# A change to a kernel

A Trainium2 kernel in raw Bass. Each change is traced through the code before it is run; then its result is given, and at the end why.

## The inputs

From the reference program:

~~~python
kernel_name = 'mk_seq_preln_d2_jaxref_r8_bd11f4'
~~~

The reference program's inputs, by name, type and shape:

~~~text
L0_attn_x: float32 [4, 256, 256]
L0_attn_Wqkv: float32 [256, 384]
L0_attn_bqkv: float32 [384]
L0_attn_Wout: float32 [256, 256]
L0_attn_bout: float32 [256]
L0_ffn_gate_w: float32 [32, 256]
L0_ffn_Wg: float32 [32, 256, 96]
L0_ffn_Wu: float32 [32, 256, 96]
L0_ffn_Wd: float32 [32, 96, 256]
L0_ffn_cWg: float32 [16, 256, 128]
L0_ffn_cWu: float32 [16, 256, 128]
L0_ffn_cWd: float32 [16, 128, 256]
L1_attn_w_in: float32 [256, 256]
L1_attn_b_in: float32 [256]
L1_attn_fm_in_w: float32 [1024, 256]
L1_attn_fm_conv_w: float32 [512, 4]
L1_attn_fm_conv_b: float32 [512]
L1_attn_fm_xproj_w: float32 [160, 512]
L1_attn_fm_dt_w: float32 [512, 128]
L1_attn_fm_dt_b: float32 [512]
L1_attn_fm_A_log: float32 [512, 16]
L1_attn_fm_D: float32 [512]
L1_attn_fm_out_w: float32 [256, 512]
L1_attn_bm_in_w: float32 [1024, 256]
L1_attn_bm_conv_w: float32 [512, 4]
L1_attn_bm_conv_b: float32 [512]
L1_attn_bm_xproj_w: float32 [160, 512]
L1_attn_bm_dt_w: float32 [512, 128]
L1_attn_bm_dt_b: float32 [512]
L1_attn_bm_A_log: float32 [512, 16]
L1_attn_bm_D: float32 [512]
L1_attn_bm_out_w: float32 [256, 512]
L1_attn_ln_g: float32 [256]
L1_attn_ln_b: float32 [256]
L1_attn_w_out: float32 [256, 256]
L1_attn_b_out: float32 [256]
L1_ffn_lut: float32 [16]
L1_ffn_gate_idx: int32 [688, 256]
L1_ffn_up_idx: int32 [688, 256]
L1_ffn_down_idx: int32 [256, 688]
~~~

## The kernel

This version passes the check below. Parts that the changes do not touch are left out, as marked.

~~~python
from contextlib import ExitStack
import numpy as np
import concourse.bass as bass
from concourse import mybir
ALU = mybir.AluOpType
ACT = mybir.ActivationFunctionType
AX = mybir.AxisListType
F32 = mybir.dt.float32
F32R = mybir.dt.float32r
U32 = mybir.dt.uint32
I32 = mybir.dt.int32
P = 128
D = 256
KC = D // P
NSEQ, SEQ = 4, 256
T = NSEQ * SEQ
NB = T // P
HALF = 512
NH = T // HALF
EPS = 1e-5
HEADS, GROUPS, HD = 16, 4, 16
# ... lines 22 to 25 left out
NEXP, TOPK, INTER = 32, 4, 96
# ... lines 27 to 29 left out
OVER = T * TOPK // P - 1
TILES = NEXP + OVER
BOTH = 2 * (INTER + CINTER)
SHIFT = 2 * INTER
PW = SHIFT + BOTH
PAIR_W = KC * PW + 3 * D
OVER_W = KC * BOTH + 2 * D
# ... lines 37 to 44 stand in the diff
SEGC = SEQ + 2 * PADC
SEGS = SEQ + 1
FI = 688
FB = [(m * P, min(P, FI - m * P)) for m in range((FI + P - 1) // P)]
# ... lines 49 to 55 left out
class Core:
    def __init__(self, nc, ctx):
        self.nc, self.ctx, self.used, self.at, self.size = nc, ctx, [], {}, {}
    def sem(self, name):
        self.used.append(self.nc.alloc_semaphore(name=name))
        return self.used[-1]
    def counters(self, prefix, names, by):
        found = [self.sem(prefix + n) for n in names.split()]
# ... lines 64 to 72 left out
    def sb(self, ctx, name, shape, dt=F32):
        made = ctx.enter_context(self.nc.sbuf_tensor(name, shape, dt))
        self.size[made.name] = 4 * int(np.prod(shape[1:]))
        self.at[made.name] = self.nc.sbuf_base - self.size[made.name]
        return made
    def over(self, name, shape, under, dt=F32, skip=0):
        assert skip + np.prod(shape[1:]) * 4 <= self.size[under.name] and self.size[under.name] % 32 == 0
        return self.nc.alloc_sbuf_tensor_at(name, shape, dt, offset=self.at[under.name] + skip)
# ... lines 81 to 84 left out
        return under, self.nc.alloc_sbuf_tensor_at(over, over_shape, F32R, offset=self.nc.sbuf_base - size)
# ... lines 86 to 89 left out
def constants(c, g):
    nc = c.nc
    s_set, s_const = c.sem("s_set"), c.sem("s_const")
    with nc.Block() as block:
        @block.gpsimd
        def _(e):
# ... lines 96 to 100 left out
            e.affine_select(out=g.ident[:, :], in_=g.ident[:, :], compare_op=ALU.not_equal, fill=1.0,
                            base=0, pattern=[[-1, P]], channel_multiplier=1).then_inc(s_const, 1)
            e.wait_ge(s_const, 3)
def layernorm(c, g, name, src, feat, loads=None, beside=None, xn=None, table=None):
    nc = c.nc
    sem = lambda n: c.sem(f"{name}_{n}")
    s_stat, s_aggr, s_var, s_sd, s_r, s_xn, s_tp, s_ev = map(sem, "stat aggr var sd r xn tp ev".split())
    with ExitStack() as ctx:
        stats = c.sb(ctx, name + "_stats", [P, NB, 6])
        mv = c.sb(ctx, name + "_mv", [P, NB, 2])
        sm = c.sb(ctx, name + "_sm", [P, 5, NB])
# ... lines 112 to 161 left out
def attention(c, g, wt, beside):
    nc = c.nc
    sem = c.sem
# ... lines 165 to 168 left out
    s_sc, s_pt, s_pv, s_op = c.counters("at_", "sc pt pv op", nc.tensor)
    s_mx, s_pe, s_ri, s_x = c.counters("at_", "mx pe ri x", nc.vector)
    s_ex, s_oe, s_pa = c.counters("at_", "ex oe pa", nc.scalar)
    NP = 8
    U = QB * HJ
    SCORES, NORMAL, TURN, VALUES, PROJECT, RESIDUAL = 1, 2, 4, 5, 6, 8
    with ExitStack() as ctx:
# ... lines 176 to 191 left out
        ri = c.sb(ctx, "ri", [P, U, GROUPS])
        oT = c.sb(ctx, "oT", [P, 2, HP, P])
        sps = c.ps(ctx, "sps", [P, 2, GROUPS, SEQ])
# ... lines 195 to 229 left out
        with nc.Block() as block:
# ... lines 231 to 441 left out
            def _(e):
# ... lines 443 to 468 left out
                def second_copy(n, u, s):
                    if u % 2:
                        e.wait_ge(s_pt, START + n + 1)
                        e.wait_ge(s_pv, START + n - 1)
                        e.activation(pT[:, u % 2, 1, :, :], tps[:, 1, :, :], ACT.Copy).then_inc(s_pa, 1)
                def exps(n, u, s):
                    e.wait_ge(s_mx, START + n + 1)
                    e.wait_ge(s_pt, START + n - (START - 1))
                    for gg in range(GROUPS):
                        a = e.activation(prob[:, u % NP, gg, :], sps[:, u % 2, gg, :], ACT.Exp,
                                         bias=mx[:, u, gg:gg + 1],
                                         accum_out=rs[:, u, gg:gg + 1])
                    a.then_inc(s_ex, 1)
                def heads_out(q, qb):
                    e.wait_ge(s_pv, START + (q + 1) * HJ)
                    e.wait_ge(s_op, START + q - 1)
                    e.activation(oT[:, qb, :, :].rearrange("p k t -> p (k t)"), ops[:, 0:HP * P],
                                 ACT.Copy).then_inc(s_oe, 1)
# ... lines 487 to 494 left out
                        heads_out(*at)
                all_steps(e, step)
HIGH = 3.0e38
# ... lines 498 to 520 stand in the diff
    xnw = c.sb(ctx, "xnw", [P, NB, XROW])
    mv, sm = c.sb(ctx, "ln2_mv", [P, NB, 2]), c.sb(ctx, "ln2_sm", [P, 4, NB])
    var, sd, r, q = (sm[:, i, :] for i in range(4))
    taken = (PSLOTS - 5) * PAIR_W * 4
    def temporary(name, shape, dt=F32):
        nonlocal taken
        made = c.over(name, shape, wring, dt, skip=taken)
        taken += 4 * int(np.prod(shape[1:]))
        return made
    lg, rest = (temporary(n, [P, NB, NEXP + TOPK]) for n in ("lg", "rest"))
# ... lines 531 to 540 stand in the diff
    iot, ioe, ioo = c.sb(ctx, "iot", [P, TILES + 1]), c.sb(ctx, "ioe", [P, NEXP]), c.sb(ctx, "ioo", [P, OVER])
    ioh = c.sb(ctx, "ioh", [P, 7])
    e1, e2 = c.sb(ctx, "e1c", [P, NEXP]), c.sb(ctx, "e2c", [P, NEXP])
    tokm, lastrow = c.sb(ctx, "tokm", [P, NB]), c.sb(ctx, "lastrow", [P, 1])
    ovend = c.sb(ctx, "ovend", [P, NEXP])
# ... lines 546 to 552 stand in the diff
    si = c.sb(ctx, "si", [P, 2, INTER + CINTER])
# ... lines 554 to 567 stand in the diff
    def over_free(i):
        if i >= OSLOTS:
            return NEXP + i - OSLOTS + 1
        last = (over_at(i) + OVER_W - 1) // PAIR_W
        return 2 * (last if last >= 4 else PSLOTS + last) + 2
    def weights(t):
        if t >= NEXP:
            o = over_at(t - NEXP)
            return [wring[:, o + k * BOTH:o + (k + 1) * BOTH] for k in range(KC)], o + KC * BOTH + D, o + KC * BOTH
        o, odd = t // 2 % PSLOTS * PAIR_W, t % 2
        s = o + KC * PW
        return [wring[:, o + k * PW + odd * SHIFT:o + k * PW + odd * SHIFT + BOTH] for k in range(KC)], s + (1 + odd) * D, s
# ... lines 580 to 586 left out
    def wait_rows(e, t):
        e.wait_ge(s_xg[t % XG], 16 * (t // XG + 1))
    def table_items(s):
        n, steps = LUT * LUTK, TILES - 3
# ... lines 591 to 594 left out
    with nc.Block() as block:
        @block.sync
        def _(e):
            def pair(p):
                o = p % PSLOTS * PAIR_W
                e.dma_start(wring[:, o:o + PAIR_W], dram["moe_two"][p, :, :]).then_inc(s_wp2[p % PSLOTS], 16)
# ... lines 601 to 607 stand in the diff
                e.wait_ge(s_d, 2 * (p - PSLOTS) + 2)
                pair(p)
            e.wait_ge(s_oi, 1)
            for i in range(OVER):
                e.wait_ge(s_d, over_free(i))
                which = e.value_load(ovi[0:1, i:i + 1], min_val=0, max_val=NEXP - 1)
# ... lines 614 to 625 stand in the diff
            e.activation(sd, var, ACT.Sqrt).then_inc(s_sd, 1)
            e.preload_act_table_set("exp_and_others")
            for b in range(NB // 2):
                e.wait_ge(s_tp, b + 1)
# ... lines 630 to 635 stand in the diff
            for k in range(KC):
                e.activation(off[:, k, :], mean[:, :], ACT.Identity, scale=wt.ln[:, 1, k:k + 1]).then_inc(s_of, 1)
            e.wait_ge(s_sh, 1)
            e.activation(xp[:, :, :], xp[:, :, :], ACT.Exp).then_inc(s_ex, 1)
# ... lines 640 to 645 stand in the diff
                    e.wait_ge(s_gu, t - 1)
                e.activation(xT[:, t % 2, :], xps[:, t % 2, 0:D], ACT.Copy).then_inc(s_xc, 1)
            def silu(t):
# ... lines 649 to 651 left out
                if second(t):
                    e.activation(si[:, t % 2, INTER:], gups[:, t % 2, 0:CINTER], ACT.Silu)
                    e.activation(si[:, t % 2, 0:INTER], gups[:, t % 2, BOTH - INTER:BOTH], ACT.Silu).then_inc(s_si, 1)
                else:
                    e.activation(si[:, t % 2, :], gups[:, t % 2, INTER:SHIFT + CINTER], ACT.Silu).then_inc(s_si, 1)
            def copy_a(t):
                e.wait_ge(s_ta, t + 1)
                if t >= 2:
                    e.wait_ge(s_d, t - 1)
                e.activation(aT[:, t % 2, :, :].rearrange("p k t -> p (k t)"), aps[:, t % 2, 0:2 * P],
# ... lines 662 to 670 stand in the diff
                if s < TILES:
                    silu(s)
                if 0 <= s - 1 < TILES:
                    copy_a(s - 1)
                if s + 2 < TILES:
# ... lines 676 to 679 left out
        def _(e):
# ... lines 681 to 683 left out
            e.tensor_scalar(var, mv[:, :, 1], EPS, None, ALU.add).then_inc(s_var, 1)
# ... lines 685 to 691 left out
            e.tensor_scalar(q, q, -0.5, 1.5, ALU.mult, ALU.add).then_inc(s_r, 1)
            e.wait_ge(s_r, 4)
            e.tensor_tensor(r, r, q, ALU.mult).then_inc(s_r, 1)
            e.wait_ge(s_r, 5)
# ... lines 696 to 701 stand in the diff
            e.wait_ge(s_le, 1)
            for n in range(NB):
                e.max(m8[:, n, :], lg[:, n, :]).then_inc(s_m8, 1)
            e.wait_ge(s_m8, NB)
            e.tensor_tensor(xp[:, :, :], lg[:, :, 0:NEXP], m8[:, :, TOPK:TOPK + 1].broadcast_to([P, NB, NEXP]),
                            ALU.subtract).then_inc(s_sh, 1)
            for n in range(NB):
                e.match_replace(rest[:, n, :], m8[:, n, :], lg[:, n, :], -HIGH).then_inc(s_mr, 1)
            e.wait_ge(s_mr, NB)
            e.tensor_scalar(mask[:, :, :], rest[:, :, 0:NEXP], -HIGH, None, ALU.is_equal).then_inc(s_mk, 1)
            e.wait_ge(s_ex, 1)
            e.scalar_tensor_tensor(me[:, :, :], rest[:, :, 0:NEXP], -HIGH, xp[:, :, :], ALU.is_equal,
                                   ALU.mult).then_inc(s_me, 1)
            e.wait_ge(s_me, 1)
            e.tensor_reduce(rsm[:, 0, :], me[:, :, :], AX.X, ALU.add).then_inc(s_sm, 1)
            e.wait_ge(s_sm, 1)
            e.reciprocal(rsm[:, 1, :], rsm[:, 0, :]).then_inc(s_rc, 1)
            e.wait_ge(s_rc, 1)
            e.tensor_tensor(xnw[:, :, D:D + NEXP], me[:, :, :], rsm[:, 1, :].unsqueeze(2)
# ... lines 721 to 775 stand in the diff
            e.scalar_tensor_tensor(wt.b_out[:, :], wps[:, 1, :], float(D), wt.b_out[:, :], ALU.mult,
                                   ALU.add).then_inc(s_wo, 1)
            e.tensor_tensor(cmp[:, :, :], ovend[:, :].unsqueeze(1).broadcast_to([P, OVER, NEXP]),
                            ioo[:, :].unsqueeze(2).broadcast_to([P, OVER, NEXP]), ALU.is_le).then_inc(s_ox, 1)
            e.wait_ge(s_ox, 1)
            e.tensor_reduce(ovx[:, :], cmp[:, :, :], AX.X, ALU.add).then_inc(s_ox, 1)
            e.wait_ge(s_ox, 2)
            e.tensor_scalar(ovx[:, :], ovx[:, :], float(NEXP - 1), None, ALU.min).then_inc(s_ox, 1)
            e.wait_ge(s_ox, 3)
            e.tensor_copy(ovi[:, :], ovx[:, :]).then_inc(s_oi, 1)
            e.tensor_tensor(own[:, :, :], ioe[:, :].unsqueeze(1).broadcast_to([P, OVER, NEXP]),
                            ovx[:, :].unsqueeze(2).broadcast_to([P, OVER, NEXP]), ALU.is_equal).then_inc(s_eq, 1)
# ... lines 788 to 791 left out
            def chosen(t):
# ... lines 793 to 795 left out
                if i == 0:
                    e.wait_ge(s_eq, 1)
                wait_rows(e, t)
                e.tensor_tensor(wm[:, b, :, :], xg[:, t % XG, D:].rearrange("p (a e) -> p a e", a=2),
                                own[:, i, :].unsqueeze(1).broadcast_to([P, 2, NEXP]), ALU.mult).then_inc(s_wm, 1)
                e.wait_ge(s_wm, i + 1)
                e.tensor_reduce(ws[:, b, :], wm[:, b, :, :], AX.X, ALU.add).then_inc(s_ws, 1)
            def hidden(t):
# ... lines 804 to 807 left out
                else:
                    w1, w2 = (xg[:, t % XG, D + i * NEXP + t:D + i * NEXP + t + 1] for i in range(2))
# ... lines 810 to 816 left out
                e.scalar_tensor_tensor(a[:, b, 0, 0:INTER], gups[:, b, ul:ul + INTER], w1, si[:, b, 0:INTER],
                                       ALU.mult, ALU.mult)
                e.scalar_tensor_tensor(a[:, b, 1, :], gups[:, b, us:us + CINTER], w2, si[:, b, INTER:],
                                       ALU.mult, ALU.mult).then_inc(s_a, 1)
            def equal(m):
# ... lines 822 to 825 left out
                else:
                    n = adds_to(m)
                    if n >= 3:
# ... lines 829 to 841 stand in the diff
                e.tensor_tensor(part, part, lt[:, n % 2, 0:LCH], ALU.add).then_inc(s_ad, 1)
            e.wait_ge(s_ox, 3)
            for k in range(LUTK):
                cast(k)
            e.wait_ge(s_z, 3)
            for s in range(TILES):
                if s >= NEXP:
                    chosen(s)
                hidden(s)
                for m in table_items(s):
                    equal(m)
# ... lines 853 to 863 stand in the diff
            e.memset(lg[:, :, NEXP:], HIGH).then_inc(s_pad, 1)
            e.memset(mean[:, :], 1.0 / D).then_inc(s_1d, 1)
            e.memset(ones[:, :], 1.0).then_inc(s_k1, 1)
            e.wait_ge(s_k1, 1)
            e.affine_select(out=tri[:, :], in_=ones[:, :], compare_op=ALU.is_gt, fill=0.0, base=0, pattern=[[1, P]],
                            channel_multiplier=-1).then_inc(s_k1, 1)
            e.iota(e1[:, :], [[P, NEXP]], base=1, channel_multiplier=0, **small).then_inc(s_k1, 1)
            e.iota(e2[:, :], [[-P, NEXP]], base=(NEXP - 1) * P, channel_multiplier=0, **small).then_inc(s_k1, 1)
            e.iota(ioh[:, :], [[P, 7]], base=P, channel_multiplier=0, **small).then_inc(s_k1, 1)
# ... lines 873 to 879 stand in the diff
            e.wait_ge(s_ft, NB // 2)
            e.wait_ge(s_lg, 1)
            for b in range(2):
                e.memset(a[:, b, 0, INTER:], 0.0).then_inc(s_z, 1)
            e.wait_ge(s_li, 1)
            e.wait_ge(s_xs, 16)
# ... lines 886 to 901 stand in the diff
                if s + XG < TILES:
                    gather(s + XG)
                if 0 <= s - 3:
# ... lines 905 to 907 left out
        def _(e):
            for b in range(NB // 2):
                for n in range(2 * b, 2 * b + 2):
                    e.wait_ge(s_xn, n + 1)
                    for k in range(KC):
                        o = k * 2 * P + n % 2 * P
# ... lines 914 to 924 stand in the diff
            for k in range(KC):
                e.matmul(wps[:, 0, :], mean[:, :], gw[:, k, :], start=k == 0, stop=k == KC - 1)
            e.wait_ge(s_of, KC)
# ... lines 928 to 930 left out
            e.wait_ge(s_k1, 2)
            e.wait_ge(s_mk, 1)
            e.matmul(rps[:, 0, :], tri[:, :], mask[:, 0, :], start=True, stop=False, skip_group_check=True)
            e.matmul(rps[:, 1:, :], ones[:, :], mask[:, 0, :].unsqueeze(1).broadcast_to([P, NB, NEXP]), start=True,
                     stop=False, skip_group_check=True)
            e.matmul(rps[:, 1:NB, :], tri[:, :], mask[:, 1:, :], start=False, stop=False, skip_group_check=True)
            for n in range(1, NB):
                mm = e.matmul(rps[:, n + 1:, :], ones[:, :], mask[:, n, :].unsqueeze(1).broadcast_to([P, NB - n, NEXP]),
# ... lines 939 to 949 stand in the diff
                if t >= 2:
                    e.wait_ge(s_xc, t - 1)
                for k in range(KC):
                    mm = e.transpose(xps[:, t % 2, k * P:(k + 1) * P], xg[:, t % XG, k * P:(k + 1) * P], g.ident[:, :])
                mm.then_inc(s_tx, 1)
            def gate_up(t):
# ... lines 956 to 961 left out
                for k in range(KC):
                    mm = e.matmul(gups[:, t % 2, 0:BOTH], xT[:, t % 2, k * P:(k + 1) * P], both[k], start=k == 0,
                                  stop=k == KC - 1)
                mm.then_inc(s_gu, 1)
            def turn_a(t):
# ... lines 967 to 969 left out
                for k in range(2):
                    mm = e.transpose(aps[:, t % 2, k * P:(k + 1) * P], a[:, t % 2, k, :], g.ident[:, :])
# ... lines 972 to 998 left out
BROWS, CROWS = 3, 5
# ... lines 1000 to 1054 left out
def mamba(c, g, dram, wt, ws, acc, hh, hl, xn, sc, first_weights):
    nc = c.nc
    sem = lambda n: c.sem("mb_" + n)
    by_seq = lambda ap: ap.rearrange("p (b s) -> p b s", s=SEQ)
    s_st, s_ag, s_va, s_sd, s_in1, s_xn, s_tp, s_ft = map(sem, "st ag va sd in1 xn tp ft".split())
    s_in, s_h, s_hh, s_hl, s_wp, s_wh, s_wl = map(sem, "in h hh hl wp wh wl".split())
    s_pad, s_A, s_dg, s_res, s_lh, s_ll = map(sem, "pad A dg res lh ll".split())
# ... lines 1062 to 1064 left out
    s_xb, s_bcc, s_bc, s_xl, s_lr, s_dm, s_ab, s_e1, s_ln, s_mx, s_dt, s_dtc, s_u = map(
        sem, "xb bcc bc xl lr dm ab e1 ln mx dt dtc u".split())
    s_uf, s_s0 = sem("uf"), sem("s0")
    s_rb, s_rc = ([sem(f"row_{n}{i}") for i in range(w)] for n, w in (("b", BROWS), ("c", CROWS)))
    s_da, s_ub, s_sc, s_hv, s_hp, s_av, s_ap, s_sk, s_g, s_om, s_oa = map(
# ... lines 1070 to 1072 left out
    with ExitStack() as ctx:
# ... lines 1074 to 1083 left out
        HB = NB // NH
        mv, sm = c.sb(ctx, "ln3_mv", [P, NB, 2]), c.sb(ctx, "ln3_sm", [P, 4, NB])
# ... lines 1086 to 1107 left out
        def conv_tensor(e, k, m):
# ... lines 1109 to 1111 left out
            for t in range(PADC):
# ... lines 1113 to 1115 left out
                mm = e.matmul(S1[:, :], sc.dg[:, m, t, :], raw[:, m % 2, :, o:o + SEQ], start=False, stop=t == PADC - 1,
                              skip_group_check=True)
# ... lines 1118 to 1202 left out
        def sum_tensor(e, k, d):
            e.wait_ge(s_mx, DB * k + d + 1)
            e.wait_ge(s_ln, DB * k + d + 1)
            e.matmul(DTB[d][:, :], g.ident[:, :], u[:, d, :], start=False, stop=True,
                     skip_group_check=True).then_inc(s_dt, 1)
# ... lines 1208 to 1222 left out
        def last_out_tensor(e):
# ... lines 1224 to 1228 left out
            for m in range(KC):
                for q in range(2):
                    e.matmul(LB[m][:, :], w.out[:, q, m * P:(m + 1) * P], sz[:, k % 2, q, :], start=q == 0, stop=False,
                             skip_group_check=True)
# ... lines 1233 to 1299 left out
        def newest_tap(e, k, m):
# ... lines 1301 to 1304 left out
            e.activation(by_seq(S1[:, :]), raw[:, m % 2, :, PADC:PADC + SEQ], ACT.Identity, bias=w.cvb[:, m:m + 1],
                         scale=w.cvw[:, m, PADC:DCONV]).then_inc(s_nt, 1)
# ... lines 1307 to 1311 left out
        def skip(e, pair, b):
# ... lines 1313 to 1319 left out
            e.activation(ya[b][:, :], xi[:, seg % 2, d, :], ACT.Identity,
                         scale=ws[seg // 2].Dv[:, d:d + 1]).then_inc(s_sk, 1)
# ... lines 1322 to 1327 left out
        def diagonals(e, m):
            e.wait_ge(s_c, DB)
            for t in range(PADC):
                e.activation(sc.dg[:, m, t, :], g.ident[:, :], ACT.Identity,
                             scale=ws[1].cvw[:, m, t:t + 1]).then_inc(s_dg, 1)
# ... lines 1333 to 1584 left out
        with nc.Block() as block:
# ... lines 1586 to 1839 left out
            def _(e):
                def add(n, at, done):
                    return e.matmul(ya[n % 2][:, :], g.ident[:, :], at, start=False, stop=False,
                                    skip_group_check=True).then_inc(done, 1)
# ... lines 1844 to 1914 left out
def finish(c, g, out, wt, acc, lh, ll):
    nc = c.nc
    sem = lambda n: c.sem("fo_" + n)
    s_t, s_z, s_bs, s_ag, s_va, s_ln, s_r, s_nw, s_x, s_xn, s_tp, s_hi, s_lo = map(
        sem, "t z bs ag va ln r nw x xn tp hi lo".split())
    s_g, s_u, s_si, s_a, s_ah, s_al, s_y, s_xo, s_o = map(sem, "g u si a ah al y xo o".split())
    M, HB = len(FB), NB // NH
# ... lines 1922 to 1925 left out
    with ExitStack() as ctx:
# ... lines 1927 to 1930 left out
        va, ri, qq = (c.sb(ctx, n, [P, 2, NB]) for n in ("fo_va", "fo_ri", "fo_qq"))
# ... lines 1932 to 1936 left out
        turned = [flat(p).rearrange("p (k t) -> p k t", k=KC) for p in pt]
# ... lines 1938 to 2145 left out
def build(nc, dram, out):
    with ExitStack() as ctx:
# ... lines 2148 to 2150 left out
        g.feat = c.sb(ctx, "feat", [P, KC, T])
        g.lutw = c.sb(ctx, "lutw", [P, LUTK * LCH])
        g.ident = c.sb(ctx, "ident", [P, P])
        g.iota_l = c.sb(ctx, "iota_l", [P, LUT])
# ... lines 2155 to 2161 stand in the diff
        wt.gate, wt.w_in, wt.w_out = (c.sb(ctx, n, [P, KC, w]) for n, w in
                                      (("gate", NEXP), ("w_in", D), ("w_out", D)))
        wt.b_in, wt.b_out = c.sb(ctx, "b_in", [P, KC]), c.sb(ctx, "b_out", [P, D])
        wt.ln = c.sb(ctx, "ln_gb", [P, 2, KC])
        s_x = [c.kept(f"x_in{q}") for q in range(NB // 2)]
        g.stats = c.sb(ctx, "x_stats", [P, NB, 6])
        wt.at_in, wt.late_in, wt.zero_in = c.kept("at_in"), c.kept("late_in"), c.kept("zero_in")
        at = ctx.enter_context(ExitStack())
        wt.wq, wt.wkv = (c.sb(at, n, [P, KC, w]) for n, w in (("wq", D), ("wkv", 2 * KV)))
        wt.wout = c.sb(at, "wout", [P, HJ // 2, D])
        wt.bq, wt.bkv, wt.bout = (c.sb(at, n, [P, w]) for n, w in (("bq", KC), ("bkv", 1), ("bout", D)))
# ... lines 2173 to 2175 left out
        def first_loads():
# ... lines 2177 to 2182 left out
            e.dma_start(wt.bout[:, :], dram["bout"].broadcast_to([P, D])).then_inc(s, 16)
            wt.at_n = 6 * 16
        def later_loads():
            e, s = nc.sync, wt.late_in
            e.dma_start(wt.gate[:, :, :], chunks("gate_wT")).then_inc(s, 16)
            e.dma_start(wt.w_in[:, :, :], chunks("w_inT")).then_inc(s, 16)
            e.dma_start(wt.b_in[:, :], dram["b_in"]).then_inc(s, 16)
            e.dma_start(wt.w_out[:, :, :], chunks("w_outT")).then_inc(s, 16)
            e.dma_start(wt.b_out[:, :], dram["b_out"].broadcast_to([P, D])).then_inc(s, 16)
            e.dma_start(wt.ln[:, 0, :], dram["ln_g"]).then_inc(s, 16)
# ... lines 2193 to 2203 stand in the diff
        at.close()
        with ExitStack() as moe:
            g.lut_f = c.sb(moe, "lut_f", [P, LUTK * LCH])
            experts(c, g, dram, wt, moe)
        c.recycle()
        acc = c.sb(ctx, "acc", [P, KC, T])
        place_of_table = c.sb(ctx, "lut_hl", [P, 2 * LUTW])
        lh, ll = (c.over(n, [P, LUTW], place_of_table, F32R, skip=4 * i * LUTW) for i, n in enumerate(("lut_h", "lut_l")))
        with ExitStack() as mm:
# ... lines 2213 to 2219 left out
            def in_place(name, shape, dt=F32):
                nonlocal at
                at += 4 * int(np.prod(shape[1:]))
                return c.over(name, shape, place_of_table, dt, skip=at - 4 * int(np.prod(shape[1:])))
# ... lines 2224 to 2236 left out
            sc.zero = c.sb(mm, "zero", [P, NHS])
# ... lines 2238 to 2247 left out
def kernel(**inputs):
# ... lines 2249 to 2258 left out
    lg, lu, sg, su = (by_feature(f["L0_ffn_" + n]) for n in ("Wg", "Wu", "cWg", "cWu"))
# ... lines 2260 to 2268 left out
    gate, up = f["L1_ffn_gate_idx"], f["L1_ffn_up_idx"]
# ... lines 2270 to 2294 left out
    dram = {k[3:]: nc.dram_tensor(k, v.shape, mybir.dt.from_np(v.dtype), kind="ExternalInput").ap()
            for k, v in arrays.items()}
# ... lines 2297 to 2300 left out
~~~

## The check

Each version is built for the chip and then run in the instruction-level simulator with its race detector on. The run must end, and the outputs must be finite and agree with the reference within bounds. A version can fail by a data race, a semaphore race, a deadlock, NaN or inf, wrong values, a read of memory that it has not written, or a refusal by the build. The simulator fills memory that was never written with NaN and refuses most reads of bytes that still belong to an earlier tile. The race detector takes semaphore waits and drains, with what follows from them, as order. Queue order serves between TensorE's matmuls and transposes, except in the row-tile case below; on another engine it does not order a compute instruction's write after an earlier compute instruction's read, whatever the distance. It also counts as data races, when nothing orders them, two engines on one PSUM bank and 32-partition quadrant, reads included; two matmuls from different row tiles of one tiling mode into one bank and quadrant; and two Pool instructions in which different Q7 cores both read or both write the same 16 partitions, the cores being counted from each operand's start partition. A wait on an engine's compute instruction covers its earlier compute instructions. Most reads of SBUF or PSUM bytes last written under another tensor's name are refused, padding included.

## Change 1, to the kernel above

~~~diff
--- before.py
+++ after.py
@@ -37,8 +37,9 @@
 PSLOTS, OSLOTS = 12, 16
 XROW = D + 2 * NEXP
 ROWS = T + P
-NACC = 4
+YB = 4
 LUTK = 5
+BY_ACT = 0
 DI, DS, DCONV, DTR = 512, 16, 4, 128
 DB = DI // P
 PADC = DCONV - 1
@@ -498,23 +499,23 @@
 def experts(c, g, dram, wt, ctx):
     nc, sem = c.nc, c.sem
     s_aggr, s_var, s_sd, s_r, s_xn, s_tp, s_ft = map(sem, [f"ln2_{n}" for n in "aggr var sd r xn tp ft".split()])
-    s_lg, s_pad, s_le, s_m8, s_mr, s_mk, s_sh, s_ex, s_me, s_sm, s_rc, s_cw, s_rk = map(
-        sem, [f"rt_{n}" for n in "lg pad le m8 mr mk sh ex me sm rc cw rk".split()])
+    s_lt, s_lT, s_lg, s_pad, s_le, s_m8, s_mr, s_mk, s_sh, s_ex, s_me, s_sm, s_rc, s_cw, s_rk = map(
+        sem, [f"rt_{n}" for n in "lt lT lg pad le m8 mr mk sh ex me sm rc cw rk".split()])
     s_1d, s_gw, s_of, s_wp, s_wo, s_k1, s_cc = map(sem, [f"rt_{n}" for n in "1d gw of wp wo k1 cc".split()])
-    s_ct, s_nf, s_ov, s_dd, s_t1, s_t2, s_key, s_v8, s_ln, s_tl, s_va = map(
-        sem, [f"sl_{n}" for n in "ct nf ov dd t1 t2 key v8 ln tl va".split()])
-    s_av, s_bv, s_ls, s_li, s_ox, s_oi, s_eq = map(sem, [f"sl_{n}" for n in "av bv ls li ox oi eq".split()])
+    s_sl, s_va = sem("sl_steps"), sem("sl_va")
+    s_av, s_ap, s_bv, s_ls, s_ts, s_ri, s_li, s_ox, s_oi, s_eq = map(sem, [f"sl_{n}" for n in "av ap bv ls ts ri li ox oi eq".split()])
     s_xs = sem("xs_out")
     s_wp2 = [sem(f"ex_wp{i}") for i in range(PSLOTS)]
     s_wo2 = [sem(f"ex_wo{i}") for i in range(OSLOTS)]
     XG = 6
     s_xg = [sem(f"ex_xg{i}") for i in range(XG)]
-    s_sc = [sem(f"ex_sc{i}") for i in range(NACC)]
-    s_ld = [sem(f"ex_ld{i}") for i in range(NACC)]
+    s_sc = [sem(f"ex_sc{i}") for i in range(YB)]
+    s_ld = [sem(f"ex_ld{i}") for i in range(NH * TOPK)]
+    HB = NB // NH
     s_z, lut_in, s_lf = sem("ex_z"), sem("ex_lut_in"), sem("ex_lf")
     s_tx, s_xc, s_gu, s_si, s_wm, s_ws, s_a, s_ta, s_ac, s_d, s_yc, s_yx = map(
         sem, [f"ex_{n}" for n in "tx xc gu si wm ws a ta ac d yc yx".split()])
-    s_eqt, s_ad = map(sem, [f"lut_{n}" for n in "eq ad".split()])
+    s_eqt, s_leq, s_ad = sem("sl_eqt"), sem("lut_eq"), sem("lut_ad")
     wring = c.sb(ctx, "wring", [P, PSLOTS * PAIR_W])
     lt = c.sb(ctx, "lt", [P, 4, LCH + 3])
     lut_i = g.lut_f.bitcast(I32)
@@ -531,10 +532,14 @@
     m8, v8 = temporary("m8", [P, NB, 8]), temporary("v8", [P, NB, 8])
     xp, me, mask, t1, t2, e1m, key = (temporary(n, [P, NB, NEXP]) for n in ("xp", "me", "mask", "t1", "t2", "e1m", "key"))
     rsm = temporary("rsm", [P, 2, NB])
-    lane, tl, va = (temporary(n, [P, NB, TOPK]) for n in ("lane", "tl", "va"))
+    lT = c.over("lgT", [NEXP, T], lt)
+    lane, lneg, tl = (temporary(n, [P, NB, TOPK]) for n in ("lane", "lneg", "tl"))
     slot = temporary("slot", [P, NB, TOPK], I32)
     place_of = temporary("place_of", [P, NB, TOPK, P], F32R)
     tile_of = temporary("tile_of", [P, NB, TOPK, TILES + 1], F32R)
+    plane = temporary("plane", [P, TOPK, TILES + 1])
+    far, tsum, spare = (temporary(n, [P, TILES + 1]) for n in ("far", "tsum", "spare"))
+    apart = c.over("apart", [P, TOPK, P], lt, skip=4 * T)
     cnt = temporary("cnt", [P, NEXP, 7])
     nfl, ovb, dd = (temporary(n, [P, NEXP]) for n in ("nfl", "ovb", "dd"))
     tri, ones, iop = (c.sb(ctx, n, [P, P]) for n in ("tri", "ones", "iop"))
@@ -546,7 +551,8 @@
     ovx, ovi = c.sb(ctx, "ovx", [P, OVER]), c.sb(ctx, "ovi", [P, OVER], I32)
     own = c.sb(ctx, "own", [P, OVER, NEXP])
     cmp = c.over("cmp", [P, OVER, NEXP], lt)
-    li = c.sb(ctx, "li", [P, TILES + 1], I32)
+    li, ri = (c.sb(ctx, n, [P, TILES + 1], I32) for n in ("li", "yi"))
+    iod = c.sb(ctx, "iod", [P, TOPK + TILES + 1])
     gw, mean, off = c.sb(ctx, "gw", [P, KC, D]), c.sb(ctx, "mean", [P, P]), c.sb(ctx, "off", [P, KC, P])
     xg = c.sb(ctx, "xg", [P, XG, XROW])
     xT = c.sb(ctx, "xT", [P, 2, D])
@@ -554,14 +560,15 @@
     wm, ws = c.sb(ctx, "wm", [P, 2, 2, NEXP]), c.sb(ctx, "wsc", [P, 2, 2])
     a = c.over("a", [P, 2, 2, P], g.feat)
     aT = c.over("aT", [P, 2, 2, P], g.feat, skip=4 * 512)
-    y = c.over("y", [P, NACC, D], g.feat, skip=4 * 1024)
-    ysum = c.over("ysum", [P, NACC, NB, D], wring, skip=4 * 8 * PAIR_W)
+    y = c.over("y", [P, YB, D], g.feat, skip=4 * 1024)
+    ysum = c.over("ysum", [P, TOPK, NB, D], wring, skip=4 * 8 * PAIR_W)
     xps, gups, aps, yps = (c.ps(ctx, n, [P, 2, HALF]) for n in ("xps", "gups", "aps", "yps"))
+    ltps = aps[0:NEXP, :, :]
     lps = xps[:, 0, 0:NB * NEXP].rearrange("p (n e) -> p n e", n=NB)
     rps = xps[:, 1, 0:(NB + 1) * NEXP].rearrange("p (n e) -> p n e", e=NEXP)
     wps = yps[:, 0, :].rearrange("p (a d) -> p a d", a=2)
-    sps = yps[:, 1, 0:TILES + 1]
-    turned = [gups[:, 0, :], gups[:, 1, :], aps[:, 0, :], aps[:, 1, :]]
+    sps = yps[:, 1, 0:TOPK * (TILES + 1)].rearrange("p (j t) -> p j t", j=TOPK)
+    turned = [gups[:, 0, :], gups[:, 1, :], yps[:, 0, :], yps[:, 1, :]]
     def over_at(i):
         k = i % OSLOTS
         return 4 * PAIR_W + k * OVER_W if k < 11 else (k - 11) * OVER_W
@@ -601,7 +608,8 @@
             for p in range(PSLOTS - 5):
                 pair(p)
             e.dma_start(lut_i[:, 0:LUTW], dram["lut_idx"]).then_inc(lut_in, 16)
-            e.wait_ge(s_li, 1)
+            e.wait_ge(s_ri, 1)
+            e.wait_ge(s_tx, 2)
             for p in range(PSLOTS - 5, PSLOTS):
                 pair(p)
             for p in range(PSLOTS, NPAIR):
@@ -614,12 +622,12 @@
                 o = over_at(i)
                 e.dma_start(wring[:, o:o + OVER_W], dram["moe_own"][bass.ds(which, 1), :, :]
                             .rearrange("a p n -> (a p) n")).then_inc(s_wo2[i % OSLOTS], 16)
-            for i in range(TILES - NACC, TILES):
-                k = i % NACC
-                e.wait_ge(s_d, TILES)
-                e.wait_ge(s_sc[k], 16 * (i // NACC + 1))
-                e.dma_start(ysum[:, k, :, :], dram["sums"][k][0:T, :].rearrange("(n p) d -> p n d", p=P)
-                            ).then_inc(s_ld[k], 16)
+            for i in range(TILES - YB, TILES):
+                e.wait_ge(s_sc[i % YB], 16 * (i // YB + 1))
+            for h in range(NH):
+                for j in range(TOPK):
+                    e.dma_start(ysum[:, j, h * HB:(h + 1) * HB, :], dram["ys"][j * ROWS + h * HALF:j * ROWS + (h + 1) * HALF, :]
+                                .rearrange("(n p) d -> p n d", p=P)).then_inc(s_ld[h * TOPK + j], 16)
         @block.scalar
         def _(e):
             e.wait_ge(s_var, 1)
@@ -630,6 +638,8 @@
                 e.activation(g.feat[:, :, 2 * b * P:(2 * b + 2) * P], turned[b].rearrange("p (k t) -> p k t", k=KC),
                              ACT.Copy).then_inc(s_ft, 1)
             e.wait_ge(wt.late_in, wt.late_n)
+            e.wait_ge(s_lt, 1)
+            e.activation(lT[:, 0:HALF], ltps[:, 0, :], ACT.Copy).then_inc(s_lT, 1)
             for k in range(KC):
                 e.activation(gw[:, k, :], wt.w_out[:, k, :], ACT.Identity, scale=wt.ln[:, 0, k:k + 1]).then_inc(s_gw, 1)
             e.wait_ge(s_1d, 1)
@@ -640,6 +650,16 @@
             e.preload_act_table_set("silu_and_others")
             e.wait_ge(s_cw, 2)
             e.dma_start(dram["xs"][0:T, :].rearrange("(n p) d -> p n d", p=P), xnw[:, :, :]).then_inc(s_xs, 16)
+            e.wait_ge(s_k1, 12)
+            e.wait_ge(s_va, 1)
+            for i, n in enumerate(range(NB - BY_ACT, NB)):
+                if i:
+                    e.wait_ge(s_ap, 2 * TOPK * i)
+                for j in range(TOPK):
+                    e.activation(apart[:, j, :], iop[:, :], ACT.Abs, bias=lneg[:, n, j:j + 1]).then_inc(s_ap, 1)
+                e.wait_ge(s_ap, 2 * TOPK * i + TOPK)
+                for j in range(TOPK):
+                    e.activation(place_of[:, n, j, :], apart[:, j, :], ACT.Relu, bias=1.0, scale=-1.0).then_inc(s_ap, 1)
             def copy_x(t):
                 e.wait_ge(s_tx, t + 1)
                 if t >= 2:
@@ -662,9 +682,9 @@
                              ACT.Copy).then_inc(s_ac, 1)
             def copy_y(t):
                 e.wait_ge(s_d, t + 1)
-                if t >= NACC:
-                    e.wait_ge(s_sc[t % NACC], 16 * (t // NACC))
-                e.activation(y[:, t % NACC, :], yps[:, t % 2, 0:D], ACT.Copy).then_inc(s_yc, 1)
+                if t >= YB:
+                    e.wait_ge(s_sc[t % YB], 16 * (t // YB))
+                e.activation(y[:, t % YB, :], yps[:, t % 2, 0:D], ACT.Copy).then_inc(s_yc, 1)
             copy_x(0)
             copy_x(1)
             for s in range(TILES + 2):
@@ -696,6 +716,8 @@
             for n in range(NB):
                 e.tensor_scalar(xnw[:, n, 0:D], g.x[:, n, :], mv[:, n, 0:1], r[:, n:n + 1],
                                 ALU.subtract, ALU.mult).then_inc(s_xn, 1)
+            e.wait_ge(s_lt, 2)
+            e.tensor_copy(lT[:, HALF:], ltps[:, 1, :]).then_inc(s_lT, 1)
             e.wait_ge(s_lg, 1)
             e.wait_ge(s_pad, 1)
             e.tensor_copy(lg[:, :, 0:NEXP], lps).then_inc(s_le, 1)
@@ -721,55 +743,72 @@
                             .broadcast_to([P, NB, NEXP]), ALU.mult).then_inc(s_cw, 1)
             e.wait_ge(s_cw, 1)
             e.tensor_scalar(xnw[:, :, D + NEXP:], xnw[:, :, D:D + NEXP], SMALL, None, ALU.mult).then_inc(s_cw, 1)
-            e.wait_ge(s_k1, 11)
+            e.wait_ge(s_k1, 12)
             e.wait_ge(s_mk, 1)
             e.tensor_tensor(e1m[:, :, :], mask[:, :, :], e1[:, :].unsqueeze(1).broadcast_to([P, NB, NEXP]),
                             ALU.mult).then_inc(s_cc, 1)
             e.wait_ge(s_rk, 1)
             e.tensor_tensor(cnt[:, :, :], rps[:, NB, :].unsqueeze(2).broadcast_to([P, NEXP, 7]),
-                            ioh[:, :].unsqueeze(1).broadcast_to([P, NEXP, 7]), ALU.is_gt).then_inc(s_ct, 1)
-            e.wait_ge(s_ct, 1)
-            e.tensor_reduce(nfl[:, :], cnt[:, :, :], AX.X, ALU.add).then_inc(s_nf, 1)
-            e.wait_ge(s_nf, 1)
-            e.tensor_tensor_scan(ovend[:, :], ones[:, 0:NEXP], nfl[:, :], 0.0, ALU.mult, ALU.add).then_inc(s_ov, 1)
-            e.wait_ge(s_ov, 1)
-            e.tensor_tensor(ovb[:, :], ovend[:, :], nfl[:, :], ALU.subtract).then_inc(s_ov, 1)
-            e.wait_ge(s_ov, 2)
-            e.scalar_tensor_tensor(dd[:, :], ovb[:, :], float(P), e2[:, :], ALU.mult, ALU.add).then_inc(s_dd, 1)
-            e.wait_ge(s_dd, 1)
+                            ioh[:, :].unsqueeze(1).broadcast_to([P, NEXP, 7]), ALU.is_gt).then_inc(s_sl, 1)
+            e.wait_ge(s_sl, 1)
+            e.tensor_reduce(nfl[:, :], cnt[:, :, :], AX.X, ALU.add).then_inc(s_sl, 1)
+            e.wait_ge(s_sl, 2)
+            e.tensor_tensor_scan(ovend[:, :], ones[:, 0:NEXP], nfl[:, :], 0.0, ALU.mult, ALU.add).then_inc(s_sl, 1)
+            e.wait_ge(s_sl, 3)
+            e.tensor_tensor(ovb[:, :], ovend[:, :], nfl[:, :], ALU.subtract).then_inc(s_sl, 1)
+            e.wait_ge(s_sl, 4)
+            e.scalar_tensor_tensor(dd[:, :], ovb[:, :], float(P), e2[:, :], ALU.mult, ALU.add).then_inc(s_sl, 1)
+            e.wait_ge(s_sl, 5)
             e.scalar_tensor_tensor(t1[:, :, :], rps[:, 0:NB, :], float(P), dd[:, :].unsqueeze(1)
-                                   .broadcast_to([P, NB, NEXP]), ALU.is_ge, ALU.mult).then_inc(s_t1, 1)
-            e.wait_ge(s_t1, 1)
-            e.tensor_tensor(t1[:, :, :], rps[:, 0:NB, :], t1[:, :, :], ALU.add).then_inc(s_t1, 1)
-            e.wait_ge(s_t1, 2)
-            e.tensor_tensor(t2[:, :, :], t1[:, :, :], mask[:, :, :], ALU.mult).then_inc(s_t2, 1)
-            e.wait_ge(s_t2, 1)
+                                   .broadcast_to([P, NB, NEXP]), ALU.is_ge, ALU.mult).then_inc(s_sl, 1)
+            e.wait_ge(s_sl, 6)
+            e.tensor_tensor(t1[:, :, :], rps[:, 0:NB, :], t1[:, :, :], ALU.add).then_inc(s_sl, 1)
+            e.wait_ge(s_sl, 7)
+            e.tensor_tensor(t2[:, :, :], t1[:, :, :], mask[:, :, :], ALU.mult).then_inc(s_sl, 1)
+            e.wait_ge(s_sl, 8)
             e.wait_ge(s_cc, 1)
-            e.tensor_tensor(key[:, :, :], t2[:, :, :], e1m[:, :, :], ALU.add).then_inc(s_key, 1)
-            e.wait_ge(s_key, 1)
+            e.tensor_tensor(key[:, :, :], t2[:, :, :], e1m[:, :, :], ALU.add).then_inc(s_sl, 1)
+            e.wait_ge(s_sl, 9)
             for n in range(NB):
-                e.max(v8[:, n, :], key[:, n, :]).then_inc(s_v8, 1)
-            e.wait_ge(s_v8, NB)
-            e.tensor_scalar(slot[:, :, :], v8[:, :, 0:TOPK], 1.0, None, ALU.subtract).then_inc(s_ln, 1)
-            e.wait_ge(s_ln, 1)
-            e.tensor_scalar(slot[:, :, :], slot[:, :, :], P - 1, None, ALU.bitwise_and).then_inc(s_ln, 1)
-            e.wait_ge(s_ln, 2)
-            e.tensor_copy(lane[:, :, :], slot[:, :, :]).then_inc(s_ln, 1)
-            e.wait_ge(s_ln, 3)
+                e.max(v8[:, n, :], key[:, n, :]).then_inc(s_sl, 1)
+            e.wait_ge(s_sl, 17)
+            e.tensor_scalar(slot[:, :, :], v8[:, :, 0:TOPK], 1.0, None, ALU.subtract).then_inc(s_sl, 1)
+            e.wait_ge(s_sl, 18)
+            e.tensor_scalar(slot[:, :, :], slot[:, :, :], P - 1, None, ALU.bitwise_and).then_inc(s_sl, 1)
+            e.wait_ge(s_sl, 19)
+            e.tensor_copy(lane[:, :, :], slot[:, :, :]).then_inc(s_sl, 1)
+            e.wait_ge(s_sl, 20)
             e.scalar_tensor_tensor(tl[:, :, :], v8[:, :, 0:TOPK], 1.0, lane[:, :, :], ALU.subtract,
-                                   ALU.subtract).then_inc(s_tl, 1)
-            e.tensor_tensor(va[:, :, :], tokm[:, :].unsqueeze(2).broadcast_to([P, NB, TOPK]), lane[:, :, :],
-                            ALU.subtract).then_inc(s_va, 1)
-            e.wait_ge(s_tl, 1)
-            e.wait_ge(s_va, 1)
+                                   ALU.subtract).then_inc(s_sl, 1)
+            e.tensor_scalar(lneg[:, :, :], lane[:, :, :], -1.0, None, ALU.mult).then_inc(s_va, 1)
+            e.wait_ge(s_sl, 21)
             for n in range(NB):
-                e.tensor_tensor(place_of[:, n, :, :], iop[:, :].unsqueeze(1).broadcast_to([P, TOPK, P]),
-                                lane[:, n, :].unsqueeze(2).broadcast_to([P, TOPK, P]), ALU.is_equal).then_inc(s_av, 1)
-                for j in range(TOPK):
-                    e.tensor_scalar(tile_of[:, n, j, :], iot[:, :], tl[:, n, j:j + 1], va[:, n, j:j + 1],
-                                    ALU.is_equal, ALU.mult).then_inc(s_bv, 1)
+                if n < NB - BY_ACT:
+                    e.tensor_tensor(place_of[:, n, :, :], iop[:, :].unsqueeze(1).broadcast_to([P, TOPK, P]),
+                                    lane[:, n, :].unsqueeze(2).broadcast_to([P, TOPK, P]), ALU.is_equal).then_inc(s_av, 1)
+                wide = [P, TOPK, TILES + 1]
+                e.tensor_tensor(tile_of[:, n, :, :], iot[:, :].unsqueeze(1).broadcast_to(wide),
+                                tl[:, n, :].unsqueeze(2).broadcast_to(wide), ALU.is_equal).then_inc(s_eqt, 1)
+                e.wait_ge(s_eqt, n + 1)
+                e.tensor_scalar(tile_of[:, n, :, :], tile_of[:, n, :, :].bitcast(F32), tokm[:, n:n + 1], None,
+                                ALU.mult).then_inc(s_bv, 1)
             e.wait_ge(s_ls, 1)
-            e.tensor_scalar(li[:, :], sps, lastrow[:, 0:1], None, ALU.add).then_inc(s_li, 1)
+            e.tensor_reduce(tsum[:, :], sps.rearrange("p j t -> p t j"), AX.X, ALU.add).then_inc(s_ts, 1)
+            e.tensor_scalar(plane[:, :, :], sps, 0.0, None, ALU.is_lt).then_inc(s_ts, 1)
+            e.wait_ge(s_ts, 1)
+            e.tensor_scalar(far[:, :], tsum[:, :], 0.0, lastrow[:, 0:1], ALU.is_equal, ALU.mult).then_inc(s_ts, 1)
+            e.wait_ge(s_ts, 3)
+            e.scalar_tensor_tensor(li[:, :], tsum[:, :], float(T), far[:, :], ALU.add, ALU.add).then_inc(s_li, 1)
+            e.tensor_tensor(plane[:, :, :], plane[:, :, :], iod[:, 0:TOPK].unsqueeze(2).broadcast_to([P, TOPK, TILES + 1]),
+                            ALU.mult).then_inc(s_ts, 1)
+            e.scalar_tensor_tensor(spare[:, :], tsum[:, :], 0.0, iod[:, TOPK:], ALU.is_equal, ALU.mult).then_inc(s_ts, 1)
+            e.wait_ge(s_ts, 4)
+            e.wait_ge(s_li, 1)
+            e.tensor_reduce(far[:, :], plane[:, :, :].rearrange("p j t -> p t j"), AX.X, ALU.add).then_inc(s_ts, 1)
+            e.wait_ge(s_ts, 6)
+            e.tensor_tensor(far[:, :], far[:, :], spare[:, :], ALU.add).then_inc(s_ts, 1)
+            e.wait_ge(s_ts, 7)
+            e.tensor_tensor(ri[:, :], far[:, :], li[:, :], ALU.add).then_inc(s_ri, 1)
             e.wait_ge(s_wp, 1)
             e.tensor_tensor(wt.w_out[:, :, :], gw[:, :, :], wps[:, 0:1, :].broadcast_to([P, KC, D]),
                             ALU.subtract).then_inc(s_wo, 1)
@@ -829,13 +868,13 @@
                         e.wait_ge(s_ad, n - 2)
                     to = lt[:, n % 2, 0:LCH]
                 e.tensor_scalar(to, g.lut_f[:, k * LCH:(k + 1) * LCH], g.iota_l[:, l:l + 1], g.lutb[:, l:l + 1],
-                                ALU.is_equal, ALU.mult).then_inc(s_eqt, 1)
+                                ALU.is_equal, ALU.mult).then_inc(s_leq, 1)
             def add(m):
                 l, k = divmod(m, LUTK)
                 if l == 0:
                     return
                 n = adds_to(m)
-                e.wait_ge(s_eqt, m + 1)
+                e.wait_ge(s_leq, m + 1)
                 if l >= 2:
                     e.wait_ge(s_ad, n - LUTK)
                 part = g.lutw[:, k * LCH:(k + 1) * LCH]
@@ -853,11 +892,13 @@
                     if m:
                         add(m - 1)
             add(LUT * LUTK - 1)
-            for n, i in enumerate(range(TILES - NACC, TILES)):
-                e.wait_ge(s_ld[i % NACC], 16)
-                if n:
-                    e.wait_ge(s_yx, n)
-                e.tensor_tensor(g.x[:, :, :], g.x[:, :, :], ysum[:, i % NACC, :, :], ALU.add).then_inc(s_yx, 1)
+            for h in range(NH):
+                at = slice(h * HB, (h + 1) * HB)
+                for j in range(TOPK):
+                    e.wait_ge(s_ld[h * TOPK + j], 16)
+                    if j:
+                        e.wait_ge(s_yx, h * TOPK + j)
+                    e.tensor_tensor(g.x[:, at, :], g.x[:, at, :], ysum[:, j, at, :], ALU.add).then_inc(s_yx, 1)
         @block.gpsimd
         def _(e):
             small = dict(allow_small_or_imprecise_dtypes=True)
@@ -873,7 +914,8 @@
             e.iota(iop[:, :], [[1, P]], base=0, channel_multiplier=0, **small).then_inc(s_k1, 1)
             e.iota(iot[:, :], [[P, TILES + 1]], base=0, channel_multiplier=0, **small).then_inc(s_k1, 1)
             e.iota(tokm[:, :], [[P, NB]], base=-T, channel_multiplier=1, **small).then_inc(s_k1, 1)
-            e.iota(lastrow[:, :], [[1, 1]], base=T, channel_multiplier=1, **small).then_inc(s_k1, 1)
+            e.iota(iod[:, :], [[0, (TOPK + TILES + 1) // YB], [ROWS, YB]], base=0, channel_multiplier=0, **small).then_inc(s_k1, 1)
+            e.iota(lastrow[:, :], [[1, 1]], base=0, channel_multiplier=1, **small).then_inc(s_k1, 1)
             e.iota(ioo[:, :], [[1, OVER]], base=0, channel_multiplier=0, **small).then_inc(s_k1, 1)
             e.iota(ioe[:, :], [[1, NEXP]], base=0, channel_multiplier=0, **small).then_inc(s_k1, 1)
             e.memset(g.lut_f[:, LUTW:], 0.0).then_inc(s_z, 1)
@@ -886,16 +928,15 @@
             e.wait_ge(wt.zero_in, wt.zero_n)
             def gather(t):
                 if t >= XG:
-                    e.wait_ge(s_tx, t - XG + 1)
                     e.wait_ge(s_a, t - XG + 1)
                 e.indirect_dma_start(xg[:, t % XG, :], None, dram["xs"],
                                      bass.IndirectOffsetOnAxis(ap=li[:, t:t + 1], axis=0)).then_inc(s_xg[t % XG], 16)
             def scatter(t):
                 e.wait_ge(s_yc, t + 1)
-                if t >= NACC:
-                    e.wait_ge(s_sc[t % NACC], 16 * (t // NACC))
-                e.indirect_dma_start(dram["sums"][t % NACC], bass.IndirectOffsetOnAxis(ap=li[:, t:t + 1], axis=0),
-                                     y[:, t % NACC, :], None, compute_op=ALU.add).then_inc(s_sc[t % NACC], 16)
+                if t == 0:
+                    e.wait_ge(s_ri, 1)
+                e.indirect_dma_start(dram["ys"], bass.IndirectOffsetOnAxis(ap=ri[:, t:t + 1], axis=0),
+                                     y[:, t % YB, :], None).then_inc(s_sc[t % YB], 16)
             for t in range(XG):
                 gather(t)
             for s in range(TILES + 3):
@@ -914,11 +955,16 @@
                         mm = e.transpose(turned[b][:, o:o + P], xnw[:, n, k * P:(k + 1) * P], g.ident[:, :])
                 mm.then_inc(s_tp, 1)
             e.wait_ge(wt.late_in, wt.late_n)
+            for h in range(NH):
+                e.wait_ge(s_ft, NB // 4 * (h + 1))
+                for k in range(KC):
+                    mm = e.matmul(ltps[:, h, :], wt.gate[:, k, :], g.feat[:, k, h * HALF:(h + 1) * HALF], start=k == 0,
+                                  stop=k == KC - 1)
+                mm.then_inc(s_lt, 1)
             for n in range(NB):
-                e.wait_ge(s_ft, n // 2 + 1)
-                for k in range(KC):
-                    mm = e.matmul(lps[:, n, :], g.feat[:, k, n * P:(n + 1) * P], wt.gate[:, k, :], start=k == 0,
-                                  stop=k == KC - 1)
+                if n % (NB // NH) == 0:
+                    e.wait_ge(s_lT, NH)
+                mm = e.transpose(lps[:, n, :], lT[:, n * P:(n + 1) * P], g.ident[0:NEXP, 0:NEXP])
             mm.then_inc(s_lg, 1)
             e.wait_ge(s_gw, KC)
             e.wait_ge(s_1d, 1)
@@ -939,11 +985,14 @@
                               start=False, stop=n == NB - 1, skip_group_check=True)
             mm.then_inc(s_rk, 1)
             for n in range(NB):
-                e.wait_ge(s_av, n + 1)
-                e.wait_ge(s_bv, TOPK * (n + 1))
+                if n < NB - BY_ACT:
+                    e.wait_ge(s_av, n + 1)
+                else:
+                    e.wait_ge(s_ap, 2 * TOPK * (n - NB + BY_ACT + 1))
+                e.wait_ge(s_bv, n + 1)
                 for j in range(TOPK):
-                    mm = e.matmul(sps, place_of[:, n, j, :], tile_of[:, n, j, :], start=n + j == 0,
-                                  stop=n == NB - 1 and j == TOPK - 1)
+                    mm = e.matmul(sps[:, j, :], place_of[:, n, j, :], tile_of[:, n, j, :], start=n == 0,
+                                  stop=n == NB - 1, skip_group_check=True)
             mm.then_inc(s_ls, 1)
             def turn_x(t):
                 wait_rows(e, t)
@@ -2155,7 +2204,7 @@
         g.lutb = c.sb(ctx, "lutb", [P, LUT])
         g.zero = c.sb(ctx, "zero_rows", [P, XROW])
         dram["xs"] = nc.dram_tensor("x_rows", (ROWS, XROW), F32, kind="Internal").ap()
-        dram["sums"] = [nc.dram_tensor(f"y_sums{i}", (ROWS, D), F32, kind="Internal").ap() for i in range(NACC)]
+        dram["ys"] = nc.dram_tensor("y_rows", (TOPK * ROWS, D), F32, kind="Internal").ap()
         dram["bc"] = nc.dram_tensor("bc_rows", (2 * DS, T), F32, kind="Internal").ap()
         wt = Shared()
         chunks = lambda name: dram[name].rearrange("(k p) n -> p k n", p=P)
@@ -2193,11 +2242,8 @@
             e.dma_start(wt.ln[:, 1, :], dram["ln_b"]).then_inc(s, 16)
             e.dma_start(g.lutb[:, :], dram["lut"].broadcast_to([P, LUT])).then_inc(s, 16)
             wt.late_n = 8 * 16
-            for i in range(NACC):
-                e.dma_start(dram["sums"][i].rearrange("(n p) d -> p n d", p=P),
-                            g.zero[:, 0:D].unsqueeze(1).broadcast_to([P, ROWS // P, D])).then_inc(wt.zero_in, 16)
             e.dma_start(dram["xs"][T:ROWS, :], g.zero[:, :]).then_inc(wt.zero_in, 16)
-            wt.zero_n = (NACC + 1) * 16
+            wt.zero_n = 16
         constants(c, g)
         layernorm(c, g, "ln1", g.x, g.feat, loads=s_x, beside=first_loads)
         attention(c, g, wt, later_loads)
~~~

### Trace

1. The hunks, in order.
 - Constants: `NACC` becomes `YB = 4`, and `BY_ACT = 0` is added.
 - Semaphores: `s_lt, s_lT, s_sl, s_ap, s_ts, s_ri, s_eqt, s_leq` are new; there are 8 `s_ld`.
 - Buffers: `lT` and `apart` over `lt`; `lneg`, `plane`, `far`, `tsum`, `spare` in `wring`; `ri` and `iod` are new. `ltps` lies in `aps`, `turned[2:4]` moves to `yps`, and `sps` becomes [P, 4, 64].
 - SP: waits `s_ri` and `s_tx`, and loads `ysum` by halves from `ys`.
 - ACT: a copy into `lT`, an `s_k1`/`s_va` wait, an empty loop, and `YB` in `copy_y`.
 - DVE: a copy into `lT`, one counter `s_sl`, a new `tile_of`, a new `li`/`ri` chain, and half adds.
 - Pool: iota `iod`; `lastrow` base 0; gather loses its `s_tx` wait; scatter is a plain write to `ys`.
 - PE: logits are made transposed and turned back; `sps` uses one column group per j.
 - DRAM: `y_rows` replaces the four sums, and their zeroing is removed.

2. Sizes. T = 1024, NB = 8, NH = 2, OVER = 31, TILES = 63, ROWS = 1152. `a[:, b, 1, :]` is written from `CINTER` columns and is 128 wide, so CINTER = 128, BOTH = 448, PW = 640, PAIR_W = 2048. Five slots give 40960 bytes. The temporaries are lg/rest 2304, m8/v8 512, seven of 1024 = 7168, rsm 64, lane/lneg/tl 384, slot 128, place_of 16384, tile_of 8192, plane 1024, three of 256 = 768, cnt 896, nfl/ovb/dd 384, in total 38208. That is 2752 bytes under the limit. `ysum` ends at 65536 + 32768 = 98304 = 12 × 8192, exactly the ring. The size of `lt` depends on LCH, which is left out; `lT` plus `apart` need 6144 bytes there.

3. Is `ltps` safe? PE writes `ltps[:, 0, :]` after `s_ft` 2 and `ltps[:, 1, :]` after `s_ft` 4, in two separate banks. ACT reads the first after `s_lt` 1 and DVE the second after `s_lt` 2. No bank has two users at once. `s_lT` is raised once by ACT and once by DVE, and PE waits for 2, the full total, so no ambiguous value is waited for.

4. Turn back: `e.transpose(lps[:, n, :], lT[:, n * P:(n + 1) * P], g.ident[0:NEXP, 0:NEXP])` takes [32, 128] to [128, 32] in fp32, always in row tile 0. DVE reads `lps` after `s_lg`. Later `cmp` reuses `lt` on DVE, after that wait. `yps` as `turned[2]` and `turned[3]` is read by ACT before `s_ft` 4, which PE awaits before `wps` and `sps`. Both reuses are ordered.

5. Counters. The Pool iotas raise `s_k1` through ones 1, tri 2, e1 3, e2 4, ioh 5, iop 6, iot 7, tokm 8, iod 9, lastrow 10, ioo 11, ioe 12, and the wait is for 12. `s_sl` counts 9 to key, 17 after eight maxes, 18, 19, 20, and 21 at tl, which agrees with the waits. `iod` has 4 + 64 = 68 elements and its pattern has 17 × 4, so it fits. With `BY_ACT` 0 the ACT loop is empty and PE never waits `s_ap`.

6. `li`/`ri` chain: `s_ts` runs tsum 1, plane 2, far 3, scaled plane 4, spare 5, far 6, far 7. The overwrite of `far` waits `s_li`, which covers its reader. `ri` waits for 7. SP then waits `s_ri` before loading slots 7 to 11; by then the DVE temporaries are finished, and PE's reads were covered by `s_ls`. The `s_tx` 2 wait needs only gathers 0 and 1, which follow `s_li`, so there is no cycle in the lines shown.

7. Removed waits. Gather t keeps `s_a` at t − 5; `hidden(t-6)` consumes `gups`, which follows `xT`, which follows `s_tx`. Scatter 4 writes the same spare rows as scatter 0 (plane t % 4). It waits `s_yc` 5, and `copy_y(4)` waited `s_sc[0]` ≥ 16, so scatter 0 has landed. The dropped `s_d` wait before `ysum` follows from the last scatters: `s_sc` follows `s_yc`, which follows `s_d` 63.

8. Now the accumulation into `sps`. All four groups lie in `yps[:, 1, 0:256]`: one 1 KiB stretch of one bank, all four quadrants. The line is `e.matmul(sps[:, j, :], place_of[:, n, j, :], tile_of[:, n, j, :], start=n == 0, stop=n == NB - 1, skip_group_check=True)`, with n outside and j inside. Do four `start=True` matmuls in one bank disturb each other? The Trainium skill (PSUM page) states that a `first_mm` matmul clears the written bits of the whole 2 KiB bank over the quadrants written, leaving the data, and that two groups open there cannot both use it.

9. By hand.
 - n = 0, j = 0: clears the bank, writes columns 0–63, sets their bits.
 - n = 0, j = 1: clears the bank again, including 0–63, and sets 64–127.
 - n = 0, j = 2: clears, sets 128–191.
 - n = 0, j = 3: clears, sets 192–255. Only these bits are set now.
 - n = 1, j = 0, start False: the bits of 0–63 are clear, so it overwrites and the n = 0 sum is lost. The same happens for j = 1 and j = 2; j = 3 adds correctly.
 - n = 2 to 7: all bits are set and every group adds.
 The old line had `start=n + j == 0` on one region, a single clear. `rps` in the kernel also has two starts, but `rps[:, 0, :]` is never accumulated into after the second, so that pattern does not rescue this one. `skip_group_check` hides the overlap from the group check.

10. Consequence. For tokens 0 to 127 the entries of planes j = 0, 1, 2 vanish from `sps`. Those lanes have `tsum` 0, so `li` = T + lane and `ri` points at spare rows. All index values stay in bounds (at most 3 × 1152 + 1151). The rows 0–127 of planes 0, 1 and 2 of `ys` are therefore written by no scatter.

11. Does anything else write those rows? The zeroing loop for `dram["sums"]` was removed, and `zero_in` now covers only `xs`; `ys` is an Internal tensor whose only visible writer is the scatter. SP then loads `dram["ys"][j * ROWS + ...]` rows 0 to 511 for each j at h = 0, including the 128 unwritten ones, into `ysum`. Never-written bytes are filled with NaN, so for block 0 this load reads NaN. The same event is also a read of unwritten DRAM; the fill makes NaN the likelier report. A zero-filled DRAM would leave wrong values instead.

12. Ranking. No race or deadlock was found in steps 3 to 7. The bank clear is certain on every schedule, since PE runs the matmuls in program order. Forecast: block 0 loses three of its four expert rows, the unwritten `ys` rows are loaded, and NaN reaches `g.x`. An uninitialised-read report is the nearest alternative.

Verdict before the run: it produces NaN or inf (chance of passing: 10 in 100).

### Result

The version produced NaN or inf.

~~~text
NonfiniteError: y_rows has 32768 nan elements, 25%
~~~

## Trying a fix

Steps 9 to 11 found it. The 32768 NaN elements in `y_rows` are 128 rows of 256, and 25% fits one `ysum` load of 512 rows. The repair clears the bank of `sps` once only, at `n` = 0, `j` = 0.

~~~diff
--- before.py
+++ after.py
@@ -992,5 +992,5 @@
                 e.wait_ge(s_bv, n + 1)
                 for j in range(TOPK):
-                    mm = e.matmul(sps[:, j, :], place_of[:, n, j, :], tile_of[:, n, j, :], start=n == 0,
+                    mm = e.matmul(sps[:, j, :], place_of[:, n, j, :], tile_of[:, n, j, :], start=n + j == 0,
                                   stop=n == NB - 1, skip_group_check=True)
             mm.then_inc(s_ls, 1)
~~~

The single start clears the bank's bits. The first matmul of `j` = 1, 2 and 3 then finds its columns clear and overwrites, and every later one adds. All 4096 token places reach `ri`, so the scatters write every loaded row of `ys`. No wait, count or space changes. What remains is a second fault hidden by the NaN, such as in the spare rows, the index chain or the final adds; recounting those showed none, so passing is likely. Chance of passing: 88 in 100.

The patched version passed the check.

The patched version passed, which confirms that the repeated starts were the fault, and the check found no second one behind the NaN; it was not run on a chip. The patch cures the fault: the groups `j` = 0, 1 and 2 keep their `n` = 0 sums. It adds no wait, gives up no part of the change, and no other printed place needs mending. With `BY_ACT` 0 the ACT loop is empty, so this pass does not test it.

## Why change 1 failed

The rule is on the Trainium skill's PSUM page: a start clears written bits for its whole 2 KiB bank over the quadrants written, so of groups in disjoint columns that are open there at once, only the first matmul issued may carry a start. The other way that the page gives for trn2 is to set the region to zero with VectorE first and use no start at all. Before the change, `start=n + j == 0` on one region gave a single start. On a chip the fault would do harm: the page measured this overwriting on trn2 without an error, and stale rows of `ys` would be added to `g.x`.

The trace in hindsight. The forecast was right. Steps 8 and 9 decided it, and steps 10 and 11 carried the lost entries to the unwritten rows. Recounted, the 38208 bytes, the 98304-byte end of `ysum`, the `s_k1` total of 12 and the `s_sl` and `s_ts` counts hold, and the patched version passed with them.

One slip, in step 1: it lists "`s_eqt, s_leq`" as new, but `s_eqt` already stood in the kernel as `lut_eq`; the change gives that semaphore to `s_leq` and reuses the name.

Step 2 left the size of `lt` open on left-out lines; the version built, so the assert in `over` held. Step 12's "NaN reaches `g.x`" goes past the message, which names only `y_rows`.

To carry over. When one PSUM accumulation is split into several column groups in one bank and their matmuls are interleaved, check that no start is issued in the same bank and quadrants while another group there still has matmuls to add, as when only the first matmul issued there carries it, or, on trn2, none does and the region is set to zero first. Then follow what a lost partial sum does to any indices built from it.
